# Class-routed MLP with layer norms and per-domain expert adapters on trn2

A Trainium2 kernel in Tile, and a series of changes to it. Each change is traced through the code, then its result is given.

Batch elements are sorted by class into tiles of four, and the classes S, N and T are processed in turn. `opening` runs four `body` calls that also prepare weights, `cascade` continues under nested `tc.If` blocks, and `turn` drains one class while starting the next. Each `body` advances up to five tiles at different stages: TensorE multiplies fp16 high and low halves, ScalarE evaluates activations, VectorE takes the norm statistics and applies the second norm, GpSimd forms remainders and stores by index, and SP loads tile tables into registers and fetches `x` and expert rows. Most SBUF stage buffers alternate by `p % 2`; in PSUM, `y` and `hid` have two copies, and `pdT` and `pup` have one each. Recorded reads and writes of the tiles become the semaphore waits between engines.

## The inputs

The reference program's inputs, by name, type and shape:

~~~text
x: float32 [128, 64, 256]
itok_B_0_2: int32 [128]
itok_B_0_15: int32 [128]
L0_cond_w1_nr: float32 [256, 256]
L0_cond_b1_nr: float32 [256]
L0_cond_w2_nr: float32 [256, 256]
L0_cond_b2_nr: float32 [256]
L0_cond_w1_tsr: float32 [256, 256]
L0_cond_b1_tsr: float32 [256]
L0_cond_w2_tsr: float32 [256, 256]
L0_cond_b2_tsr: float32 [256]
L0_cond_w1_sr: float32 [256, 512]
L0_cond_b1_sr: float32 [512]
L0_cond_w2_sr: float32 [512, 256]
L0_cond_b2_sr: float32 [256]
L0_cond_w3_sr: float32 [256, 256]
L0_cond_b3_sr: float32 [256]
L0_cond_gamma: float32 [256]
L0_cond_beta: float32 [256]
L1_cond_down_W: float32 [64, 256]
L1_cond_down_b: float32 [64]
L1_cond_up_W: float32 [256, 64]
L1_cond_up_b: float32 [256]
L1_cond_expert_W: float32 [16, 64, 64]
L1_cond_expert_b: float32 [16, 64]
L1_cond_domain_emb: float32 [16, 64]
L1_cond_ln_gamma: float32 [256]
L1_cond_ln_beta: float32 [256]
~~~

## The kernel

This version passes the check below.

~~~python
from contextlib import ExitStack
import numpy as np
import concourse.bass as bass
import concourse.bacc as bacc
import concourse.tile as tile
from concourse import mybir
from concourse.bass_utils import run_bass_kernel_spmd
F32 = mybir.dt.float32
F16 = mybir.dt.float16
I32 = mybir.dt.int32
AF = mybir.ActivationFunctionType
ALU = mybir.AluOpType
AX = mybir.AxisListType
ET = mybir.EngineType
PSUM = bass.MemoryType.PSUM
P = 128
B, S, H, A, E = 128, 64, 256, 64, 16
SC = 64.0
EPS = 1e-5
NE = E + 2
LEAD = 4
NMAX = {"S": 32, "N": 34, "T": 32}
BASE = {"S": 0, "N": 32, "T": 66}
NT = 98
SLOTS = 4 * NT
FAR = 1000.0
BIG = 8192.0
YD = H + A
AHEAD = 3
LAST = 100
class Pack:
    def __init__(self, **parts):
        self.at, n = {}, 0
        for k, a in parts.items():
            self.at[k] = (n, a.shape[1:])
            n += int(np.prod(a.shape[1:]))
        self.array = np.ascontiguousarray(
            np.concatenate([a.reshape(a.shape[0], -1) for a in parts.values()], axis=1)
        )
    def view(self, t, k):
        n, shape = self.at[k]
        v = t[:, n : n + int(np.prod(shape))]
        if len(shape) == 2:
            v = v.rearrange("p (a b) -> p a b", a=shape[0])
        return v
def layout(x, itok_B_0_2, itok_B_0_15, **w):
    f = lambda a: np.ascontiguousarray(np.asarray(a))
    w = {k.replace("L0_cond_", "").replace("L1_cond_", ""): f(v) for k, v in w.items()}
    two = lambda a: f(a.reshape(-1, P, a.shape[1]).transpose(1, 0, 2))
    col = lambda a: f(a.reshape(-1, P).T)
    rep = lambda a, n=P: f(np.broadcast_to(a.reshape(1, -1), (n, a.size)))
    r = np.arange(P, dtype=np.float32)
    packs = {
        "ids": Pack(cls=f(itok_B_0_2).reshape(B, 1), dom=f(itok_B_0_15).reshape(B, 1)),
        "pc": Pack(tri=(r[:, None] < r[None, :]).astype(np.float32), bid=r[:, None],
                   ident=np.eye(P, dtype=np.float32)),
        "pd": Pack(dwT=two(w["down_W"].T), gamc=col(w["gamma"]), betc=col(w["beta"]),
                   dwb=np.tile(w["down_b"], 2).reshape(P, 1), b1s=col(w["b1_sr"]), b2s=col(w["b2_sr"]),
                   b1n=col(w["b1_nr"]), b1t=col(w["b1_tsr"]), bocs=col(w["b3_sr"]), bocn=col(w["b2_nr"]),
                   boct=col(w["b2_tsr"])),
        "w1s": Pack(w=two(w["w1_sr"])),
        "wos": Pack(wo=two(w["w3_sr"]), woT=two(w["w3_sr"].T)),
        "w2s": Pack(w=two(w["w2_sr"])),
        "wn": Pack(w1=two(w["w1_nr"]), wo=two(w["w2_nr"]), woT=two(w["w2_nr"].T)),
        "wt": Pack(w1=two(w["w1_tsr"]), wo=two(w["w2_tsr"]), woT=two(w["w2_tsr"].T)),
        "rows": Pack(gam=rep(w["gamma"], 1), lng=rep(w["ln_gamma"], 1), lnb=rep(w["ln_beta"], 1)),
        "brow": Pack(s=rep(w["b3_sr"], 1), n=rep(w["b2_nr"], 1), t=rep(w["b2_tsr"], 1),
                     upb=rep(w["up_b"], 1), beta=rep(w["beta"], 1)),
        "ex": Pack(w=f(np.concatenate([w["expert_W"]] * 2, axis=1).transpose(1, 0, 2))),
        "eb": Pack(b=f(w["expert_b"].T), emb=f(w["domain_emb"].T)),
        "upT": Pack(w=f(np.concatenate([w["up_W"].T, w["up_W"].T], axis=0))),
    }
    arrays = {"xT": f(f(x).reshape(B, S, 2, P).transpose(0, 3, 2, 1)).reshape(B, P, 2 * S)}
    arrays.update({k: p.array for k, p in packs.items()})
    return arrays, packs
class Builder:
    def __init__(self, tc, nc, d, packs, out):
        self.tc, self.nc, self.d, self.packs, self.out = tc, nc, d, packs, out
    def sb(self, name, shape, dt=F32):
        return self.sp.tile(shape, dt, name=name)
    def load(self, name, eng=None, dt=F32, rows=None):
        src = self.d[name]
        n = rows or src.shape[0]
        t = self.sb("i_" + name, [n, src.shape[1]], dt)
        (eng or self.nc.sync).dma_start(t, src.to_broadcast([n, src.shape[1]]) if rows else src)
        pack = self.packs[name]
        return {k: pack.view(t, k) for k in pack.at}
    def build(self):
        tc = self.tc
        with ExitStack() as es:
            es.enter_context(tc.manual_schedule())
            self.sp = es.enter_context(tc.tile_pool(name="sp", bufs=1))
            self.pp = es.enter_context(tc.tile_pool(name="pp", bufs=1, space=PSUM))
            self.y = [self.pp.tile([P, 2, 512], F32, name=f"y{i}") for i in range(2)]
            self.hid = [self.pp.tile([P, 512], F32, name=f"hid{i}") for i in range(2)]
            self.pdT = self.pp.tile([P, 2, P], F32, name="pdT")
            self.pup = self.pp.tile([P, 2, H], F32, name="pup")
            self.buffers()
            self.prologue()
            self.cascade()
    def buffers(self):
        t2 = lambda n, s, dt=F32: [self.sb(f"{n}{i}", s, dt) for i in range(2)]
        self.xr = [self.sb(f"xr{i}", [P, 4, 2 * S]) for i in range(AHEAD + 1)]
        self.xfirst = {(c, p): self.sb(f"xf{c}{p}", [P, 4, 2 * S]) for c in "NT" for p in range(AHEAD)}
        self.xh, self.xl = t2("xh", [P, 2, 256], F16), t2("xl", [P, 2, 256], F16)
        self.g, self.gh, self.gl = t2("g", [P, 2, 256]), t2("gh", [P, 2, 256], F16), t2("gl", [P, 2, 256], F16)
        self.s1g = self.sb("s1g", [P, 4, 256])
        self.s1h, self.s1l = self.sb("s1h", [P, 4, 256], F16), self.sb("s1l", [P, 4, 256], F16)
        self.st1, self.st2 = t2("st1", [P, 6]), t2("st2", [P, 6])
        self.v1, self.rs1, self.nm1 = t2("v1", [P, 2]), t2("rs1", [P, 2]), t2("nm1", [P, 2])
        self.v2, self.rs2 = t2("v2", [P, 2]), t2("rs2", [P, 2])
        self.ds = t2("ds", [P, 2, 2, A])
        self.zt = t2("zt", [P, 2, H])
        self.hg, self.t1, self.t2 = t2("hg", [P, 2, P]), t2("t1", [P, 2, P], F16), t2("t2", [P, 2, P], F16)
        self.u = t2("u", [P, 4, 2 * H], F16)
        self.y2, self.o = t2("y2", [P, 2, H]), t2("o", [P, 2, H])
        self.idx = self.sb("idx", [P, LEAD], I32)
    def split(self, src, hi, lo, scale=SC, dve=False):
        nc = self.nc
        if dve:
            nc.vector.tensor_scalar(hi, src, scale, None, ALU.mult)
        else:
            nc.scalar.activation(hi, src, AF.Copy, scale=scale)
        nc.vector.scalar_tensor_tensor(lo, src, scale, hi, ALU.mult, ALU.subtract)
    def split_pool(self, src, wide, hi, lo):
        nc = self.nc
        nc.scalar.activation(wide, src, AF.Copy, scale=SC)
        nc.scalar.activation(hi, src, AF.Copy, scale=SC)
        nc.gpsimd.tensor_tensor(lo, wide, hi, ALU.subtract)
    def prologue(self):
        nc, sb = self.nc, self.sb
        V = nc.vector
        ids = self.load("ids", dt=I32)
        pc = self.load("pc", eng=nc.scalar)
        exw = self.load("ex")["w"]
        upT = self.upT = self.load("upT", eng=nc.scalar)["w"]
        pd = self.pd = self.load("pd", eng=nc.scalar)
        w1s = self.load("w1s", eng=nc.scalar)["w"]
        w2s = self.load("w2s", eng=nc.scalar)["w"]
        self.ident, self.bid, self.tri = pc["ident"], pc["bid"], pc["tri"]
        rowS = sb("rowS", [P, 128])
        nc.gpsimd.iota(rowS, [[1, 128]], base=-int(FAR), channel_multiplier=0, allow_small_or_imprecise_dtypes=True)
        self.mhalf = sb("mhalf", [P, 2])
        nc.gpsimd.memset(self.mhalf, -0.5)
        warm = sb("warm", [P, 2])
        nc.scalar.activation(warm, self.mhalf, AF.Gelu)
        self.ut = sb("ut", [P, NE, 2 * H], F16)
        nc.gpsimd.memset(self.ut[A:P, :, H : 2 * H], 0.0)
        row = sb("row", [P, SLOTS])
        nc.gpsimd.iota(row, [[1, SLOTS]], base=0, channel_multiplier=0, allow_small_or_imprecise_dtypes=True)
        ones = sb("ones", [P, P])
        nc.gpsimd.memset(ones, 1.0)
        avg = sb("avg", [P, P])
        nc.gpsimd.memset(avg, 1.0 / H)
        base = sb("base", [P, 4])
        nc.gpsimd.memset(base[:, 0:1], 0.0)
        nc.gpsimd.memset(base[:, 1:2], 4.0 * BASE["N"])
        nc.gpsimd.memset(base[:, 2:3], 4.0 * BASE["T"])
        self.one16 = sb("one16", [P, P], F16)
        nc.gpsimd.memset(self.one16, 1.0)
        for i in range(2):
            nc.gpsimd.memset(self.t1[i][A:P], 1.0)
        m = sb("m", [P, 4])
        V.tensor_scalar(m[:, 0:1], ids["cls"], 2, None, ALU.is_equal)
        bid16 = sb("bid16", [P, 1], F16)
        V.tensor_copy(bid16, self.bid)
        pr, pr2 = self.hid
        nc.tensor.matmul(pr[:, 0:1], self.tri, m[:, 0:1], start=True, stop=True)
        dS = sb("dS", [P, 1])
        V.scalar_tensor_tensor(dS, m[:, 0:1], -FAR, pr[:, 0:1], ALU.mult, ALU.add)
        oh = sb("oh", [P, SLOTS], F16)
        V.tensor_scalar(oh[:, 0:128], rowS, dS, None, ALU.is_equal)
        nc.tensor.matmul(pr2[0:1, 0:128], bid16, oh[:, 0:128], start=True, stop=True)
        self.tx = sb("tx", [1, 128], I32)
        V.tensor_copy(self.tx, pr2[0:1, 0:128])
        for p in range(AHEAD):
            self.fetch_x("S", p, self.sp_values(self.tx[:, 4 * p : 4 * p + 4], B - 1))
            if p == 0:
                self.late_wos = self.load("wos")
        self.eb = self.load("eb")
        self.brow = self.sb("brow", [33, 5 * H])
        nc.sync.dma_start(self.brow, self.d["brow"].to_broadcast([33, 5 * H]))
        rk, ms = sb("rk", [P, 8]), sb("ms", [P, 1])
        ti, ti2 = sb("ti", [P, 4], I32), sb("ti2", [P, 4], I32)
        tf = self.tf = sb("tf", [P, 4])
        cnt = sb("cnt", [P, 3])
        cnti = self.cnti = sb("cnti", [P, 6], I32)
        dest, ev = sb("dest", [P, 1]), sb("ev", [P, 4])
        ev16 = sb("ev16", [P, 1], F16)
        dg = sb("dg", [P, 2, A])
        dgc = self.dgc = sb("dgc", [P, 2, A])
        pdt = self.pdT.rearrange("p a b -> p (a b)")
        b32 = sb("b32", [P, P], F16)
        self.idh, self.idl = sb("idh", [P, 2, P + A], F16), sb("idl", [P, 2, A], F16)
        def ranks():
            nc.tensor.matmul(pr[:, 0:4], self.tri, m, start=True, stop=True)
            nc.tensor.matmul(pr[:, 4:8], ones, m, start=True, stop=True)
        def average():
            for k in range(2):
                nc.tensor.matmul(pdt[:, 0:A], avg, dg[:, k], start=(k == 0), stop=(k == 1))
        ts, tt = V.tensor_scalar, V.tensor_tensor
        steps = [
            lambda: ts(m[:, 1:2], ids["cls"], 0, None, ALU.is_equal),
            lambda: ts(m[:, 2:3], ids["cls"], 1, None, ALU.is_equal),
            lambda: ts(ev[:, 0:1], ids["dom"], -1.0, float(E), ALU.max, ALU.min),
            lambda: V.tensor_reduce(ms, m[:, 0:3], AX.X, ALU.add),
            lambda: ts(ev[:, 1:2], ev[:, 0:1], -1.0, E + 1.0, ALU.is_equal, ALU.mult),
            lambda: ts(m[:, 3:4], ms, -1.0, 1.0, ALU.mult, ALU.add),
            ranks,
            lambda: ts(ev[:, 2:3], ev[:, 0:1], float(E), None, ALU.is_equal),
            lambda: ts(b32, self.bid.to_broadcast([P, P]), 32.0, -BIG, ALU.mult, ALU.add),
            lambda: tt(ev[:, 3:4], ev[:, 1:2], ev[:, 2:3], ALU.add),
            lambda: V.tensor_copy(rk, pr[:, 0:8]),
            lambda: tt(ev16, ev[:, 3:4], ev[:, 0:1], ALU.add),
            lambda: ts(ti, rk[:, 4:8], 3.0, None, ALU.add),
            lambda: tt(base[:, 0:3], base[:, 0:3], rk[:, 0:3], ALU.add),
            lambda: ts(ti2, ti, 2, None, ALU.arith_shift_right),
        ]
        steps2 = [
            lambda: V.tensor_copy(tf, ti2),
            lambda: ts(dg[:, 0], pd["dwT"][:, 0], pd["gamc"][:, 0:1], None, ALU.mult),
            lambda: ts(base[:, 3:4], tf[:, 1:2], 4.0, 4.0 * BASE["N"], ALU.mult, ALU.add),
            lambda: (ts(dg[:, 1], pd["dwT"][:, 1], pd["gamc"][:, 1:2], None, ALU.mult), average()),
            lambda: tt(base[:, 3:4], base[:, 3:4], rk[:, 3:4], ALU.add),
            lambda: V.tensor_copy(cnt, tf[:, 0:3]),
            lambda: tt(base, base, m, ALU.mult),
            lambda: tt(cnt[:, 1:2], tf[:, 1:2], tf[:, 3:4], ALU.add),
            lambda: V.tensor_reduce(dest, base, AX.X, ALU.add),
            lambda: ts(cnti[:, 0:3], cnt, float(LEAD), None, ALU.max),
            lambda: ts(oh, row, dest, None, ALU.is_equal),
            lambda: ts(cnti[:, 3:6], cnti[:, 0:3], 1, None, ALU.bitwise_and),
        ]
        for f in steps:
            f()
        ew = self.ew = sb("ew", [P, E, A], F16)
        nc.scalar.activation(ew, exw, AF.Copy, scale=SC)
        V.scalar_tensor_tensor(ew[A:P], exw[A:P], SC, ew[A:P], ALU.mult, ALU.subtract)
        self.uh, self.ul = sb("uh", [P, H], F16), sb("ul", [P, H], F16)
        self.split(upT, self.uh, self.ul)
        w1h, w1l = sb("w1sh", [P, 2, 2 * H], F16), sb("w1sl", [P, 2, 2 * H], F16)
        for k in range(2):
            self.split(w1s[:, k], w1h[:, k], w1l[:, k])
        self.W = {"S1": (w1h, w1l)}
        self.b1s, self.b2s, self.b1t = pd["b1s"], pd["b2s"], pd["b1t"]
        w2h, w2l = sb("w2sh", [P, 4, H], F16), sb("w2sl", [P, 4, H], F16)
        wide = sb("wide", [P, 4, H])
        self.expert_products(range(0, 3))
        for i in range(2):
            sl = slice(2 * i, 2 * i + 2)
            self.split_pool(w2s[:, sl], wide[:, sl], w2h[:, sl], w2l[:, sl])
            if i == 0:
                self.xsplit("S", 0)
        self.W["S2"] = (w2h, w2l)
        for f in steps2:
            f()
        nc.gpsimd.tensor_scalar(self.idh[:, 0, 0:P], self.ident, SC, None, ALU.mult)
        nc.gpsimd.tensor_scalar(self.idh[:, 1, A : A + P], self.ident, SC, None, ALU.mult)
        self.expert_splits(0)
        for k in range(2):
            tt(dgc[:, k], dg[:, k], pdt[:, 0:A], ALU.subtract)
        self.dest_ready = (row, oh, ev16, b32, bid16)
        self.expert_splits(1)
    def tables(self):
        nc, sb, V = self.nc, self.sb, self.nc.vector
        row, oh, ev16, b32, bid16 = self.dest_ready
        p1 = self.pup.rearrange("p a b -> p (a b)")
        nc.tensor.matmul(p1[0:1, 0:SLOTS], bid16, oh, start=True, stop=True)
        self.tab = sb("tab", [1, NT, 8], I32)
        nc.gpsimd.memset(self.tab[:, NT - AHEAD :, 0:4], 0)
        V.tensor_copy(self.tab[:, 0 : NT - AHEAD, 0:4],
                      p1[0:1, 4 * AHEAD : SLOTS].rearrange("o (t j) -> o t j", j=4))
        nc.tensor.matmul(p1[0:1, 0:SLOTS], ev16, oh, start=True, stop=True)
        V.tensor_copy(self.tab[:, :, 4:8], p1[0:1, 0:SLOTS].rearrange("o (t j) -> o t j", j=4))
    def store_rows(self):
        nc, sb, V = self.nc, self.sb, self.nc.vector
        row, oh, ev16, b32, bid16 = self.dest_ready
        p1 = self.pup.rearrange("p a b -> p (a b)")
        nc.tensor.matmul(p1[:, 0:SLOTS], b32, oh, start=True, stop=True)
        r = sb("r32", [P, 1])
        for j in range(4):
            nc.gpsimd.iota(r[32 * j : 32 * j + 32], [[0, 1]], base=int(BIG), channel_multiplier=1,
                           allow_small_or_imprecise_dtypes=True)
        self.sidx = sb("sidx", [P, NT], I32)
        for j in range(4):
            s = slice(32 * j, 32 * j + 32)
            V.tensor_scalar(self.sidx[s], p1[s, 0:SLOTS].rearrange("p (t j) -> p t j", j=4)[:, :, j], r[s], None, ALU.add)
    def prep_out(self, c, wo, woT):
        nc, sb = self.nc, self.sb
        pdt = self.pdT.rearrange("p a b -> p (a b)")
        for m in range(2):
            for k in range(2):
                nc.tensor.matmul(
                    pdt[:, m * A : (m + 1) * A], woT[:, k, m * P : (m + 1) * P], self.dgc[:, k],
                    start=(k == 0), stop=(k == 1),
                )
        wd = sb(f"wd{c}", [P, 2, A])
        nc.vector.tensor_copy(wd, pdt[:, 0 : 2 * A].rearrange("p (m a) -> p m a", m=2))
        boc = self.pd["boc" + c]
        pb = self.pup[:, 0]
        for k in range(2):
            nc.tensor.matmul(
                pb[0:33, 0:A], boc[:, k : k + 1].to_broadcast([P, 33]), self.dgc[:, k],
                start=(k == 0), stop=(k == 1),
            )
        h, l = sb(f"wo{c}h", [P, 2, YD], F16), sb(f"wo{c}l", [P, 2, YD], F16)
        ends = lambda t: t.rearrange("p m (s c) -> p m s c", s=5)[:, :, 0:5, :]
        self.split(wo[:, :, 0:P], h[:, :, 0:P], l[:, :, 0:P], dve=True)
        self.split(wo[:, :, P:H], h[:, :, P + A : YD], l[:, :, P + A : YD], dve=True)
        self.split(wd, h[:, :, P : P + A], l[:, :, P : P + A], dve=True)
        self.W[c.upper() + "o"] = (h, l)
        br = sb(f"br{c}", [33, YD])
        n = "snt".index(c) * H
        nc.gpsimd.tensor_copy(br[:, 0:P], self.brow[:, n : n + P])
        nc.gpsimd.tensor_copy(br[:, P + A : YD], self.brow[:, n + P : n + H])
        nc.vector.tensor_copy(br[:, P : P + A], pb[0:33, 0:A])
        bh, bl = sb(f"bh{c}", [33, YD], F16), sb(f"bl{c}", [33, YD], F16)
        self.split(br, bh, bl, dve=True)
        bias = sb(f"bias{c}", [P, YD], F16)
        nc.gpsimd.memset(bias, 0.0)
        nc.vector.tensor_copy(bias[0:1], bh[0:1])
        nc.vector.tensor_copy(bias[32:33], bl[32:33])
        self.W[c.upper() + "b"] = bias
    def prep_first(self, c, w):
        h, l = self.sb(f"w1{c}h", [P, 2, H], F16), self.sb(f"w1{c}l", [P, 2, H], F16)
        self.split(w, h, l)
        self.W[c.upper() + "1"] = (h, l)
    def factors(self):
        nc, V, row = self.nc, self.nc.vector, self.dest_ready[0]
        nn = NMAX["N"]
        nf = self.sb("nf", [P, nn])
        V.tensor_scalar(nf, row[:, 0:nn], self.tf[:, 1:2], None, ALU.is_lt)
        self.bn = self.sb("bn", [P, 2, nn])
        for k in range(2):
            V.tensor_scalar(self.bn[:, k], nf, self.pd["b1n"][:, k : k + 1], None, ALU.mult)
        self.sn = self.sb("sn", [P, nn])
        V.tensor_scalar(self.sn, nf, 1.0 / SC, None, ALU.mult)
    def expert_ps(self, i):
        return self.y[i // 2 % 2][:, i % 2].rearrange("p (e f) -> p e f", e=2)
    def expert_products(self, todo):
        nc, ew = self.nc, self.ew
        for i in todo:
            for j in range(2):
                w = ew[:, 2 * i + j]
                o = self.expert_ps(i)[:, j]
                for h in (0, A):
                    nc.tensor.matmul(o[h : h + A], w, self.uh, start=True, stop=False, tile_position=(0, h))
                for h in (0, A):
                    nc.tensor.matmul(o[h : h + A], w[0:A], self.ul[0:A], start=False, stop=True, tile_position=(0, h))
    def expert_splits(self, i):
        nc, ut = self.nc, self.ut
        s = slice(2 * i, 2 * i + 2)
        if i < E // 2:
            src, scale = self.expert_ps(i), 1.0 / SC
        else:
            src, scale = self.upT.unsqueeze(1).to_broadcast([P, 2, H]), SC
        nc.scalar.activation(ut[:, s, 0:H], src, AF.Copy, scale=scale)
        nc.vector.scalar_tensor_tensor(
            ut[0:A, s, H : 2 * H], src[0:A], scale, ut[0:A, s, 0:H], ALU.mult, ALU.subtract)
    def expert_bias(self):
        nc, sb, V, ut = self.nc, self.sb, self.nc.vector, self.ut
        bt = sb("bt", [A, NE])
        exb, emb = self.eb["b"], self.eb["emb"]
        V.tensor_tensor(bt[:, 0:E], exb, emb, ALU.add)
        V.tensor_copy(bt[:, E : E + 1], emb[:, 0:1])
        V.tensor_copy(bt[:, E + 1 : NE], emb[:, E - 1 : E])
        ub, bb = sb("ub", [NE, H]), sb("bb", [NE, H])
        V.tensor_tensor(ub, self.brow[0:NE, 3 * H : 4 * H], self.brow[0:NE, 4 * H : 5 * H], ALU.add)
        ps = self.pup[0:NE, 0]
        nc.tensor.matmul(ps, bt, self.upT[0:A], start=True, stop=True)
        V.tensor_tensor(bb, ps, ub, ALU.add)
        bbh, bbl = sb("bbh", [NE, H], F16), sb("bbl", [NE, H], F16)
        self.split(bb, bbh, bbl)
        nc.sync.dma_start(ut[A : A + 1, :, H : 2 * H], bbh)
        nc.sync.dma_start(ut[A + 1 : A + 2, :, H : 2 * H], bbl)
    def down_bias(self):
        nc, sb, V = self.nc, self.sb, self.nc.vector
        dw2 = sb("dw2", [P, 2, 2, A])
        for j in range(2):
            V.tensor_copy(dw2[:, :, j], self.pd["dwT"])
        pdt = self.pdT.rearrange("p a b -> p (a b)")
        for k in range(2):
            nc.tensor.matmul(
                pdt[:, 0:1], dw2[:, k].rearrange("p a b -> p (a b)"), self.pd["betc"][:, k : k + 1],
                start=(k == 0), stop=(k == 1),
            )
        self.db = sb("db", [P, 1])
        V.tensor_tensor(self.db, pdt[:, 0:1], self.pd["dwb"], ALU.add)
    def read_counts(self):
        _, v = self.nc.values_load_multi_w_load_instructions(
            self.cnti[0:1, 0:6], min_val=0, max_val=max(NMAX.values()),
            skip_runtime_bounds_check_because="tile counts of at most 34",
        )
        self.counts = {
            c: self.nc.s_assert_within(n, LEAD, NMAX[c], skip_runtime_bounds_check_because="at least LEAD, see above")
            for c, n in zip("SNT", v[0:3])
        }
        self.odd = dict(zip("SNT", v[3:6]))
    def sp_values(self, ap, hi):
        _, v = self.nc.values_load_multi_w_load_instructions(
            ap, engines=[ET.SP], min_val=0, max_val=hi,
            skip_runtime_bounds_check_because="batch numbers and expert rows worked out above",
        )
        return v
    def xbuf(self, c, p):
        return self.xfirst.get((c, p), self.xr[p % (AHEAD + 1)])
    def fetch_x(self, c, p, v):
        dst = self.xbuf(c, p)
        for j in range(4):
            self.nc.sync.dma_start(dst[:, j], self.d["xT"][bass.ds(v[j], 1)].rearrange("o p f -> p (o f)"))
    def fetch_first(self, c, p):
        self.fetch_x(c, p, self.sp_values(self.tab[:, BASE[c] + p - AHEAD, 0:4], B - 1))
    def fetch(self, c, p):
        t = BASE[c] + p
        v = self.sp_values(self.tab[:, t], B - 1)
        if p + AHEAD < NMAX[c]:
            self.fetch_x(c, p + AHEAD, v)
        return v
    def fetch_u(self, c, p, v):
        for j in range(4):
            e = self.nc.s_assert_within(v[4 + j], 0, NE - 1, skip_runtime_bounds_check_because="rows worked out above")
            src = self.ut[:, bass.ds(e, 1)].rearrange("p o f -> p (o f)")
            self.nc.sync.dma_start(self.u[p % 2][:, j], src)
    def xsplit(self, c, p):
        if p >= NMAX[c]:
            return
        nc = self.nc
        src = self.xbuf(c, p).rearrange("p j (k t) -> p k j t", k=2)
        h = self.xh[p % 2].rearrange("p k (j t) -> p k j t", j=4)
        l = self.xl[p % 2].rearrange("p k (j t) -> p k j t", j=4)
        nc.scalar.activation(h, src, AF.Copy)
        nc.gpsimd.tensor_tensor(l, src, h, ALU.subtract)
    def mm3(self, out, w, m, rhs, nk):
        nc = self.nc
        (wh, wl), (rh, rl) = w, rhs
        n = 0
        for k in range(nk):
            for a, b in ((wh, rh), (wl, rh), (wh, rl)):
                nc.tensor.matmul(out, a[:, k, m * P : (m + 1) * P], b[:, k], start=(n == 0), stop=(n == 3 * nk - 1))
                n += 1
    def L1(self, c, p):
        nc = self.nc
        x = (self.xh[p % 2], self.xl[p % 2])
        for m in range(4 if c == "S" else 2):
            ps = self.hid[m % 2][:, 0:256]
            self.mm3(ps, self.W[c + "1"], m, x, 2)
            if c == "S":
                nc.scalar.activation(self.s1g[:, m], ps, AF.Gelu, bias=self.b1s[:, m : m + 1], scale=1.0 / SC)
                self.hl(self.s1g[:, m], self.s1h[:, m], self.s1l[:, m])
            elif c == "T":
                nc.scalar.activation(self.g[p % 2][:, m], ps, AF.Gelu, bias=self.b1t[:, m : m + 1], scale=1.0 / SC)
            else:
                nc.scalar.activation(
                    self.g[p % 2][:, m], ps, AF.Gelu, bias=self.bn[:, m, p : p + 1], scale=self.sn[:, p : p + 1])
    def hl(self, g, h, l):
        self.nc.scalar.activation(h, g, AF.Copy)
        self.nc.gpsimd.tensor_tensor(l, g, h, ALU.subtract)
    def ghi(self, p):
        self.nc.scalar.activation(self.gh[p % 2], self.g[p % 2], AF.Copy)
    def glo(self, p):
        self.nc.gpsimd.tensor_tensor(self.gl[p % 2], self.g[p % 2], self.gh[p % 2], ALU.subtract)
    def L2(self, p):
        nc = self.nc
        for m in range(2):
            ps = self.hid[m % 2][:, 0:256]
            self.mm3(ps, self.W["S2"], m, (self.s1h, self.s1l), 4)
            nc.scalar.activation(self.g[p % 2][:, m], ps, AF.Gelu, bias=self.b2s[:, m : m + 1], scale=1.0 / SC)
        self.ghi(p)
    def X(self, c, p):
        nc = self.nc
        xh, xl = self.xh[p % 2], self.xl[p % 2]
        for par in range(2):
            y = self.y[p % 2][:, par]
            nc.tensor.matmul(y[:, 0:YD], self.one16, self.W[c + "b"], start=True, stop=False)
            for k in range(2):
                s = slice(0, P + A) if k == 0 else slice(P, YD)
                nc.tensor.matmul(y[:, s], xh[:, k, par::2], self.idh[:, k], start=False, stop=False)
                nc.tensor.matmul(y[:, P : P + A], xh[:, k, par::2], self.idl[:, k], start=False, stop=False)
                nc.tensor.matmul(y[:, s], xl[:, k, par::2], self.idh[:, k], start=False, stop=False)
    def G(self, c, p):
        nc = self.nc
        wh, wl = self.W[c + "o"]
        gh, gl = self.gh[p % 2], self.gl[p % 2]
        for par in range(2):
            y = self.y[p % 2][:, par, 0:YD]
            n = 0
            for k in range(2):
                for a, b in ((gh, wh), (gh, wl), (gl, wh)):
                    nc.tensor.matmul(y, a[:, k, par::2], b[:, k], start=False, stop=(n == 5))
                    n += 1
    def yv(self, p):
        y = self.y[p % 2][:, :, 0 : 2 * (P + A)].rearrange("p e (s c) -> p e s c", s=2)
        return y[:, :, :, 0:P]
    def stats1(self, p):
        V = self.nc.vector
        V.bn_stats(self.st1[p % 2], self.yv(p).rearrange("p e s c -> p s c e"))
        V.tensor_scalar(self.v1[p % 2], self.st1[p % 2][:, 2::3], 1.0 / (H * SC * SC), EPS, ALU.mult, ALU.add)
    def pow1(self, p):
        self.nc.gpsimd.tensor_tensor(self.rs1[p % 2], self.v1[p % 2], self.mhalf, ALU.pow)
    def nmean1(self, p):
        self.nc.vector.scalar_tensor_tensor(
            self.nm1[p % 2], self.st1[p % 2][:, 1::3], -1.0, self.rs1[p % 2], ALU.mult, ALU.mult)
    def dscale(self, p):
        for par in range(2):
            self.nc.scalar.activation(
                self.ds[p % 2][:, par], self.y[p % 2][:, par, P : P + A].unsqueeze(1).to_broadcast([P, 2, A]),
                AF.Copy, scale=self.rs1[p % 2][:, par : par + 1],
            )
    def norm1(self, p):
        for par in range(2):
            self.nc.scalar.activation(
                self.zt[p % 2][:, par].rearrange("p (s c) -> p s c", s=2), self.yv(p)[:, par], AF.Identity,
                bias=self.nm1[p % 2][:, par : par + 1], scale=self.rs1[p % 2][:, par : par + 1],
            )
    def dT(self, p):
        for par in range(2):
            self.nc.tensor.transpose(
                self.pdT[:, par], self.ds[p % 2][:, par].rearrange("p a b -> p (a b)"), self.ident)
    def dgelu(self, p):
        nc = self.nc
        nc.scalar.activation(self.hg[p % 2], self.pdT, AF.Gelu, bias=self.db, scale=1.0 / SC)
        nc.scalar.activation(self.t2[p % 2], self.hg[p % 2], AF.Copy)
    def dlo(self, p):
        nc, t1, t2, g = self.nc, self.t1[p % 2], self.t2[p % 2], self.hg[p % 2]
        nc.vector.tensor_tensor(t2[A:P], g[A:P], t2[A:P], ALU.subtract)
        nc.vector.tensor_copy(t1[0:A], t2[0:A])
    def up(self, p):
        nc = self.nc
        t1, t2, u = self.t1[p % 2], self.t2[p % 2], self.u[p % 2]
        for par in range(2):
            for n in range(2):
                for j in range(4):
                    s = slice(32 * j, 32 * j + 32)
                    o = self.pup[s, par]
                    if n == 0:
                        nc.tensor.matmul(o, t2[:, par, s], u[:, j, 0:H], start=True, stop=False, tile_position=(0, 32 * j))
                    else:
                        nc.tensor.matmul(
                            o, t1[0 : A + 2, par, s], u[0 : A + 2, j, H : 2 * H], start=False, stop=True,
                            tile_position=(0, 32 * j),
                        )
    def second(self, p):
        V = self.nc.vector
        z = self.zt[p % 2]
        V.tensor_tensor(z, z, self.gam.unsqueeze(1).to_broadcast([P, 2, H]), ALU.mult)
        V.tensor_tensor(self.y2[p % 2], z, self.pup, ALU.add)
    def stats2(self, p):
        V = self.nc.vector
        V.bn_stats(self.st2[p % 2], self.y2[p % 2].rearrange("p e c -> p c e"))
        V.tensor_scalar(self.v2[p % 2], self.st2[p % 2][:, 2::3], 1.0 / H, SC * SC * EPS, ALU.mult, ALU.add)
        self.nc.gpsimd.tensor_tensor(self.rs2[p % 2], self.v2[p % 2], self.mhalf, ALU.pow)
    def norm2(self, p):
        V = self.nc.vector
        o, y2, st = self.o[p % 2], self.y2[p % 2], self.st2[p % 2]
        for par in range(2):
            V.scalar_tensor_tensor(
                y2[:, par], y2[:, par], st[:, 3 * par + 1 : 3 * par + 2], self.lng, ALU.subtract, ALU.mult)
        for par in range(2):
            V.scalar_tensor_tensor(
                o[:, par], y2[:, par], self.rs2[p % 2][:, par : par + 1], self.lnb, ALU.mult, ALU.add)
    def store(self, c, p):
        if p >= LAST:
            k = self.tail.index(p)
            idx = self.idx[:, k : k + 1]
        else:
            idx = self.sidx[:, BASE[c] + p : BASE[c] + p + 1]
        self.nc.gpsimd.indirect_dma_start(
            out=self.out.rearrange("b (r e) f -> (b r) (e f)", e=2),
            out_offset=bass.IndirectOffsetOnAxis(ap=idx, axis=0),
            in_=self.o[p % 2].rearrange("p e f -> p (e f)"), in_offset=None,
            bounds_check=B * 32 - 1, oob_is_err=False,
        )
    def body(self, cur, prev=None, back=None, last=None, fin=None, at={}):
        v = None
        S = cur and cur[0] == "S"
        first = cur == ("S", 0)
        if cur and not first:
            v = self.fetch(*cur)
        parts = []
        add = lambda name, cond, f, *a: parts.append((name, f, a) if cond else (name, None, a))
        cp, pp, bp, lp, fp = [t and t[1] for t in (cur, prev, back, last, fin)]
        early = cur == ("S", 1)
        add("pow1", back, self.pow1, bp)
        add("second", last, self.second, lp)
        add("early", early, self.L1, *(cur or ()))
        add("X", prev, self.X, *(prev or ()))
        add("dscale", back, self.dscale, bp)
        add("nmean1", back, self.nmean1, bp)
        add("glo", prev, self.glo, pp)
        add("xsplit", cur and not S, self.xsplit, cur and cur[0], cur and cp + 1)
        add("L1", cur and not early, self.L1, *(cur or ()))
        add("dT", back, self.dT, bp)
        add("dgelu", back, self.dgelu, bp)
        add("stats2", last, self.stats2, lp)
        add("norm2", fin, self.norm2, fp)
        add("dlo", back, self.dlo, bp)
        add("norm1", back, self.norm1, bp)
        add("ghi", cur and not S, self.ghi, cp)
        add("G", prev, self.G, *(prev or ()))
        add("stats1", prev, self.stats1, pp)
        add("xsplitS", S, self.xsplit, cur and cur[0], cur and cp + 1)
        add("L2", S, self.L2, cp)
        add("up", back, self.up, bp)
        add("store", fin, self.store, *(fin or ()))
        for name, f, a in parts:
            if f:
                f(*a)
            if name in at:
                at[name]()
        if first:
            self.v0 = self.fetch(*cur)
        elif cur:
            if early:
                self.fetch_u("S", 0, self.v0)
            self.fetch_u(*cur, v)
        if "end" in at:
            at["end"]()
    def cascade(self):
        tc, nc = self.tc, self.nc
        before = None
        for c in "SNT":
            if before is None:
                self.opening()
            else:
                self.turn(before, c)
            with ExitStack() as es:
                for p in range(LEAD, NMAX[c]):
                    es.enter_context(tc.If(self.counts[c] > p))
                    self.body(*[(c, p - i) for i in range(5)])
            before = c
        self.turn(before, None)
    def opening(self):
        nc = self.nc
        first = lambda c, p: lambda: self.fetch_first(c, p)
        def splits(*todo):
            for i in todo:
                self.expert_splits(i)
        def zero_mid():
            self.expert_products(range(3, 6))
            self.tables()
            self.expert_bias()
            splits(2, 3)
            self.split(self.dgc[:, 0], self.idh[:, 0, P : P + A], self.idl[:, 0], dve=True)
            self.split(self.dgc[:, 1], self.idh[:, 1, 0:A], self.idl[:, 1], dve=True)
        def zero_end():
            self.expert_products(range(6, 8))
            self.prep_out("s", self.late_wos["wo"], self.late_wos["woT"])
        def one_early():
            splits(4, 5)
        def one_mid():
            splits(6, 7, 8)
            self.down_bias()
        def load_a():
            rows = self.load("rows", rows=P)
            self.gam, self.lng, self.lnb = rows["gam"], rows["lng"], rows["lnb"]
            self.wn = self.load("wn")
            self.fetch_first("N", 0)
        def one():
            self.store_rows()
            self.factors()
        def load_b():
            self.wt = self.load("wt")
            self.fetch_first("N", 1)
            self.fetch_first("N", 2)
        def two():
            self.prep_first("n", self.wn["w1"])
            self.prep_out("n", self.wn["wo"], self.wn["woT"])
        def load_c():
            for p in range(AHEAD):
                self.fetch_first("T", p)
        def three():
            self.prep_first("t", self.wt["w1"])
            self.prep_out("t", self.wt["wo"], self.wt["woT"])
            self.read_counts()
        s = lambda p: ("S", p) if p >= 0 else None
        plan = (
            {"L1": zero_mid, "L2": zero_end},
            {"early": one_early, "G": one_mid, "L2": one, "end": load_a},
            {"L2": two, "end": load_b},
            {"L2": three, "end": load_c},
        )
        for p, at in enumerate(plan):
            self.body(*[s(p - i) for i in range(5)], at=at)
    def turn(self, a, c):
        nc = self.nc
        at = lambda p: (c, p) if c and p >= 0 else None
        with self.tc.If(self.odd[a] == 1) as odd:
            self.leave(a, LAST + 4)
            self.body(None, *[(a, LAST + 4 - i) for i in range(4)])
            if c:
                self.xsplit(c, 0)
            for p in range(LEAD if c else 3):
                self.body(*self.line(a, LAST + 4, c, p, True))
        with odd.Else():
            self.leave(a, LAST + 5)
            if c:
                self.xsplit(c, 0)
            for p in range(LEAD):
                self.body(*self.line(a, LAST + 5, c, p, False))
    def line(self, a, L, c, p, gap):
        out = []
        for i in range(5):
            q = p - i
            if q >= 0:
                out.append((c, q) if c else None)
            else:
                q += 1 if gap else 0
                out.append((a, L + 1 + q) if q < 0 and L + 1 + q > L - 4 else None)
        return out
    def leave(self, a, L):
        n = self.counts[a]
        self.tail = [L - 3, L - 2, L - 1, L]
        self.nc.vector.tensor_copy(self.idx, self.sidx[:, bass.ds(n + (BASE[a] - LEAD), LEAD)])
def kernel(**inputs):
    arrays, packs = layout(**inputs)
    nc = bacc.Bacc("TRN2", target_bir_lowering=False, num_devices=1)
    d = {
        k: nc.dram_tensor(f"in_{k}", a.shape, mybir.dt.from_np(a.dtype), kind="ExternalInput").ap()
        for k, a in arrays.items()
    }
    out = nc.dram_tensor("out_0_dram", (B, S, H), F32, kind="ExternalOutput").ap()
    with tile.TileContext(nc) as tc:
        Builder(tc, nc, d, packs, out).build()
    r = run_bass_kernel_spmd(nc, [{f"in_{k}": a for k, a in arrays.items()}], core_ids=[0])
    return r.results[0]["out_0_dram"]
~~~

## The check

Each version is built for the chip and then run in the instruction-level simulator with its race detector on. The run must end, and the outputs must be finite and agree with the reference within bounds. A version can fail by a data race (a PSUM bank conflict among them), a semaphore race, a deadlock, NaN or inf, wrong values, a read of memory that it has not written, or a refusal by the build. The simulator fills memory that was never written with NaN and refuses most reads of bytes that still belong to an earlier tile. Tile gives a tile its slot at its first write; tiles of one tag take their slots in the order in which the code first writes them, while other ready work may be reordered; a deadlock over slots is found when the kernel is built.

## Change 1, to the kernel above

~~~diff
--- before.py
+++ after.py
@@ -287,32 +287,29 @@
     def prep_out(self, c, wo, woT):
         nc, sb = self.nc, self.sb
         pdt = self.pdT.rearrange("p a b -> p (a b)")
+        pb = pdt[:, P : P + A]
         for m in range(2):
             for k in range(2):
                 nc.tensor.matmul(
                     pdt[:, m * A : (m + 1) * A], woT[:, k, m * P : (m + 1) * P], self.dgc[:, k],
                     start=(k == 0), stop=(k == 1),
                 )
-        wd = sb(f"wd{c}", [P, 2, A])
-        nc.vector.tensor_copy(wd, pdt[:, 0 : 2 * A].rearrange("p (m a) -> p m a", m=2))
         boc = self.pd["boc" + c]
-        pb = self.pup[:, 0]
         for k in range(2):
             nc.tensor.matmul(
-                pb[0:33, 0:A], boc[:, k : k + 1].to_broadcast([P, 33]), self.dgc[:, k],
-                start=(k == 0), stop=(k == 1),
+                pb[0:33], boc[:, k : k + 1].to_broadcast([P, 33]), self.dgc[:, k], start=(k == 0), stop=(k == 1),
             )
+        wd, br = sb(f"wd{c}", [P, 2, A]), sb(f"br{c}", [33, YD])
+        nc.vector.tensor_copy(wd, pdt[:, 0 : 2 * A].rearrange("p (m a) -> p m a", m=2))
+        nc.vector.tensor_copy(br[:, P : P + A], pb[0:33])
         h, l = sb(f"wo{c}h", [P, 2, YD], F16), sb(f"wo{c}l", [P, 2, YD], F16)
-        ends = lambda t: t.rearrange("p m (s c) -> p m s c", s=5)[:, :, 0:5, :]
-        self.split(wo[:, :, 0:P], h[:, :, 0:P], l[:, :, 0:P], dve=True)
-        self.split(wo[:, :, P:H], h[:, :, P + A : YD], l[:, :, P + A : YD], dve=True)
+        for s, o in ((slice(0, P), slice(0, P)), (slice(P, H), slice(P + A, YD))):
+            self.split(wo[:, :, s], h[:, :, o], l[:, :, o], dve=True)
         self.split(wd, h[:, :, P : P + A], l[:, :, P : P + A], dve=True)
         self.W[c.upper() + "o"] = (h, l)
-        br = sb(f"br{c}", [33, YD])
         n = "snt".index(c) * H
         nc.gpsimd.tensor_copy(br[:, 0:P], self.brow[:, n : n + P])
         nc.gpsimd.tensor_copy(br[:, P + A : YD], self.brow[:, n + P : n + H])
-        nc.vector.tensor_copy(br[:, P : P + A], pb[0:33, 0:A])
         bh, bl = sb(f"bh{c}", [33, YD], F16), sb(f"bl{c}", [33, YD], F16)
         self.split(br, bh, bl, dve=True)
         bias = sb(f"bias{c}", [P, YD], F16)
@@ -609,11 +606,11 @@
         if first:
             self.v0 = self.fetch(*cur)
         elif cur:
+            if "fetch" in at:
+                at["fetch"]()
             if early:
                 self.fetch_u("S", 0, self.v0)
             self.fetch_u(*cur, v)
-        if "end" in at:
-            at["end"]()
     def cascade(self):
         tc, nc = self.tc, self.nc
         before = None
@@ -649,24 +646,20 @@
         def one_mid():
             splits(6, 7, 8)
             self.down_bias()
-        def load_a():
+        def loads():
+            self.wn = self.load("wn")
             rows = self.load("rows", rows=P)
             self.gam, self.lng, self.lnb = rows["gam"], rows["lng"], rows["lnb"]
-            self.wn = self.load("wn")
-            self.fetch_first("N", 0)
+            for p in range(AHEAD):
+                self.fetch_first("N", p)
+            self.wt = self.load("wt")
+            self.fetch_first("T", 0)
         def one():
             self.store_rows()
             self.factors()
-        def load_b():
-            self.wt = self.load("wt")
-            self.fetch_first("N", 1)
-            self.fetch_first("N", 2)
         def two():
             self.prep_first("n", self.wn["w1"])
             self.prep_out("n", self.wn["wo"], self.wn["woT"])
-        def load_c():
-            for p in range(AHEAD):
-                self.fetch_first("T", p)
         def three():
             self.prep_first("t", self.wt["w1"])
             self.prep_out("t", self.wt["wo"], self.wt["woT"])
@@ -674,9 +667,9 @@
         s = lambda p: ("S", p) if p >= 0 else None
         plan = (
             {"L1": zero_mid, "L2": zero_end},
-            {"early": one_early, "G": one_mid, "L2": one, "end": load_a},
-            {"L2": two, "end": load_b},
-            {"L2": three, "end": load_c},
+            {"early": one_early, "G": one_mid, "L2": one, "fetch": loads},
+            {"L2": two, "fetch": lambda: self.fetch_first("T", 1)},
+            {"L2": three, "fetch": lambda: self.fetch_first("T", 2)},
         )
         for p, at in enumerate(plan):
             self.body(*[s(p - i) for i in range(5)], at=at)
~~~

`prep_out` places its bias product in `pdT` beside the `wd` product, and early loads are regrouped under a "fetch" hook before `fetch_u`. Two things are to be checked: whether the `wd` columns of `pdT` keep their sums through the bias group's `start` matmul, and whether `v` and `self.v0` still hold their tiles' expert rows when `fetch_u` runs after the hook.

The `wd` products fill columns 0 to 127 of `pdt`, and `pb = pdt[:, P : P + A]` is columns 128 to 191, all within one 2 KiB bank. Each of the three groups runs `k = 0` with `start` and `k = 1` with `stop` before the next group begins, and matmuls complete in program order. The PSUM page of the Trainium skill states that a starting matmul clears the bank's written bits and leaves its data. Both `wd` groups are closed when the bias group clears those bits, so their sums stand. The two VectorE copies wait for the matmuls that wrote their columns.

`v` is bound at the head of `body` by `self.fetch(*cur)`, and `self.v0` at the end of the first body, eight values each. `loads` calls `fetch_first` four times. Each call makes its own `sp_values` load of four values and hands them straight to `fetch_x`, so entries 4 to 7 of `v` and `self.v0` are unchanged. By then `expert_splits` has been called for 0 to 8, which fills all 18 rows of `ut`.

Verdict: it passes the check.

Result: the version passed the check.

## Change 2, to the kernel above

~~~diff
--- before.py
+++ after.py
@@ -674,7 +674,7 @@
         s = lambda p: ("S", p) if p >= 0 else None
         plan = (
             {"L1": zero_mid, "L2": zero_end},
-            {"early": one_early, "G": one_mid, "L2": one, "end": load_a},
+            {"G": one_mid, "L2": one, "end": load_a},
             {"L2": two, "end": load_b},
             {"L2": three, "end": load_c},
         )
~~~

The plan entry for the second `body` call loses its `early` hook, so `one_early` is no longer called there. Two things are to be checked: whether every product in `self.y[0]` has been consumed before `X` for tile 0 writes that buffer, and whether every row of `self.ut` that `fetch_u` can select has been written.

`expert_ps` places products 4 and 5 in the two halves of `self.y[0]`, and `expert_products(range(3, 6))` in `zero_mid` writes them there. Their reader is `splits(4, 5)` in `one_early`, which the plan no longer calls. `X` for tile 0, in the second body, writes columns 0 to 319 of both halves with `start=True`. The products are overwritten unread. That stops nothing by itself, since it is TensorE writing over its own results.

`expert_splits(i)` fills `ut[:, s, 0:H]` and `ut[0:A, s, H : 2 * H]` for rows `2 * i` and `2 * i + 1`. The remaining calls are 0 and 1 in `prologue`, 2 and 3 in `zero_mid`, and 6, 7 and 8 in `one_mid`: rows 0 to 7 and 12 to 17. Rows 8 to 11 receive only the memset of `self.ut[A:P, :, H : 2 * H]` and the two bias DMAs from `expert_bias`.

`ev16` passes domain ids 0 to 15 unchanged, so a batch element of domain 8 to 11 makes `fetch_u` copy a row of `ut` that is partly unwritten. A chip would fetch stale weights.

Verdict: it reads memory that it has not written, or goes out of bounds.

Result: the version read memory that it had not written, or went out of bounds.

~~~text
RuntimeError: Attempt to read data for sbuf tensor ut_143 (id: 70) accessed memory that's partially uninitialized
~~~

## Change 3, to the kernel above

~~~diff
--- before.py
+++ after.py
@@ -335,7 +335,7 @@
         self.sn = self.sb("sn", [P, nn])
         V.tensor_scalar(self.sn, nf, 1.0 / SC, None, ALU.mult)
     def expert_ps(self, i):
-        return self.y[i // 2 % 2][:, i % 2].rearrange("p (e f) -> p e f", e=2)
+        return self.y[i % 2][:, i // 2 % 2].rearrange("p (e f) -> p e f", e=2)
     def expert_products(self, todo):
         nc, ew = self.nc, self.ew
         for i in todo:
~~~

`expert_ps` now picks the `self.y` buffer by `i % 2` and the half within it by `i // 2 % 2`, swapping the two indices. Two things are to be checked: whether each later call of `expert_products` writes only halves that `expert_splits` has already read, and whether every product held in `self.y[0]` is read before `X` for tile 0 writes there.

With the new index, products 0 to 3 go to `y[0]` half 0, `y[1]` half 0, `y[0]` half 1 and `y[1]` half 1, and products 4 to 7 repeat that order. `zero_mid` writes 3, 4 and 5; 4 and 5 replace 0 and 1, which `prologue` has split. `zero_end` writes 6 and 7 over 2 and 3, which `splits(2, 3)` has read. Every reuse among the products is ordered.

After `zero_end`, `y[0]` holds product 4 in half 0 and product 6 in half 1. In the second body `one_early` reads products 4 and 5. `X` for tile 0 then writes columns 0 to 319 of both halves of `y[0]` with `start=True`, and `G` accumulates there. `splits(6, 7, 8)` runs in `one_mid`, after `G`.

`expert_splits(6)` therefore takes tile 0's sums as `ut` row 12, all 256 columns, and as the first 64 columns of row 13. The rest of row 13 survives, since a start clears bits and not data (the Trainium skill's PSUM page). The read is ordered and finite, but elements of domains 12 and 13 use wrong expert weights.

Verdict: it gives wrong values.

Result: the version gave wrong values.

~~~text
output 0 (128, 64, 256): relative error 4.554e-02 (under 2e-2 is asked for); farthest at (34, 55, 156): 0.2651002109050751 for -0.6386637687683105
~~~

## Change 4, to the kernel above

~~~diff
--- before.py
+++ after.py
@@ -265,12 +265,13 @@
         row, oh, ev16, b32, bid16 = self.dest_ready
         p1 = self.pup.rearrange("p a b -> p (a b)")
         nc.tensor.matmul(p1[0:1, 0:SLOTS], bid16, oh, start=True, stop=True)
-        self.tab = sb("tab", [1, NT, 8], I32)
+        self.tab = sb("tab", [1, NT + 1, 8], I32)
         nc.gpsimd.memset(self.tab[:, NT - AHEAD :, 0:4], 0)
+        nc.gpsimd.memset(self.tab[:, 0, 4:8], 0)
         V.tensor_copy(self.tab[:, 0 : NT - AHEAD, 0:4],
                       p1[0:1, 4 * AHEAD : SLOTS].rearrange("o (t j) -> o t j", j=4))
         nc.tensor.matmul(p1[0:1, 0:SLOTS], ev16, oh, start=True, stop=True)
-        V.tensor_copy(self.tab[:, :, 4:8], p1[0:1, 0:SLOTS].rearrange("o (t j) -> o t j", j=4))
+        V.tensor_copy(self.tab[:, 1:, 4:8], p1[0:1, 0:SLOTS].rearrange("o (t j) -> o t j", j=4))
     def store_rows(self):
         nc, sb, V = self.nc, self.sb, self.nc.vector
         row, oh, ev16, b32, bid16 = self.dest_ready
@@ -286,7 +287,8 @@
             V.tensor_scalar(self.sidx[s], p1[s, 0:SLOTS].rearrange("p (t j) -> p t j", j=4)[:, :, j], r[s], None, ALU.add)
     def prep_out(self, c, wo, woT):
         nc, sb = self.nc, self.sb
-        pdt = self.pdT.rearrange("p a b -> p (a b)")
+        pdt = self.pup.rearrange("p a b -> p (a b)")
+        pb = pdt[:, P : P + A]
         for m in range(2):
             for k in range(2):
                 nc.tensor.matmul(
~~~

`self.tab` gains one entry and its expert rows are stored one entry later, while `prep_out` forms the `wd` product in `pup` instead of `pdT`. Two things are to be checked: whether `wd` is copied out before the `pb` matmuls write the same `pup` columns, and whether `fetch` reads from `self.tab` the expert rows of the tile that `fetch_u` serves.

The `woT` matmuls now write columns 0 to 127 of `pup`. The later line `pb = self.pup[:, 0]` rebinds `pb`, so the bias matmuls write partitions 0 to 32 of columns 0 to 63, over part of that product. `nc.vector.tensor_copy(wd, ...)` stands between them, and the first bias matmul waits for it as a write after a read. In the order of `body` the hook also stands after `second`, which reads `pup`, and before `up`, which writes it. `wd` is copied whole.

Slot `4 * t + j` of `p1` belongs to tile `t`. The `ev16` copy now stores tile `t`'s rows at `self.tab[:, t + 1, 4:8]`, while `fetch` still reads `self.tab[:, t]` with `t = BASE[c] + p`. So `v[4 + j]` is the expert row of tile `t - 1`, and `fetch_u` loads it into `self.u[p % 2]` for tile `t`. Tile 0 gets the memset zeros, which is row 0 four times, and tile 1 gets tile 0's rows.

Entries 0 to 3 and `sidx` are not shifted, so `x` and the stores match their tile. All rows are in range and written, but elements are projected through another tile's experts.

Verdict: it gives wrong values.

Result: the version gave wrong values.

~~~text
output 0 (128, 64, 256): relative error 6.604e-01 (under 2e-2 is asked for); farthest at (21, 12, 236): 0.42848315834999084 for -3.813978672027588
~~~
